# A change to a kernel

A Trainium2 kernel in Tile for eight cores. Each change is traced through the code before it is run; then its result is given, and at the end why.

## The inputs

From the reference program:

~~~python
kernel_name = 'mk_early_fusion_d1_tok_img768_r4_e32d27'
~~~

The reference program's inputs, by name, type and shape, before any split over the cores:

~~~text
x: bfloat16 [16, 3, 96, 96]
txt: bfloat16 [16, 32, 192]
L0_tok_W: bfloat16 [192, 768]
L0_tok_bias: bfloat16 [192]
L0_attn_qkv_w: bfloat16 [576, 192]
L0_attn_qkv_b: bfloat16 [576]
L0_attn_proj_w: bfloat16 [192, 192]
L0_attn_proj_b: bfloat16 [192]
L0_ffn_Wg: bfloat16 [192, 4]
L0_ffn_bg: bfloat16 [4]
L0_ffn_We: bfloat16 [4, 192, 8]
L0_ffn_be: bfloat16 [4, 8]
L0_ffn_W1: bfloat16 [4, 8, 192, 768]
L0_ffn_b1: bfloat16 [4, 8, 768]
L0_ffn_W2: bfloat16 [4, 8, 768, 192]
L0_ffn_b2: bfloat16 [4, 8, 192]
~~~

## The kernel

This version passes the check below.

~~~python
import concourse.bass as bass
from concourse import mybir
from concourse.masks import make_identity
from concourse.kernels.custom_comms.mesh import tile_mesh_allgather_device, tile_mesh_alltoall_device
BF = mybir.dt.bfloat16
F32 = mybir.dt.float32
ACT = mybir.ActivationFunctionType
ALU = mybir.AluOpType
AX = mybir.AxisListType
ALL = ("core_a", "core_b", "hbm")
GRP = [list(range(8))]
N = 68
def input_shard_spec():
    return {
        "x": (ALL, None, None, None),
        "txt": (ALL, None, None),
        "L0_ffn_We": (("core_a", "core_b"), None, None),
        "L0_ffn_be": (("core_a", "core_b"), None),
        "L0_ffn_W1": (("core_a", "core_b"), "hbm", None, None),
        "L0_ffn_b1": (("core_a", "core_b"), "hbm", None),
        "L0_ffn_W2": (("core_a", "core_b"), "hbm", None, None),
        "L0_ffn_b2": (("core_a", "core_b"), "hbm", None),
    }
def kernel(tc, ins, outs):
    nc = tc.nc
    ins = {k: v[tuple(slice(None) for _ in v.shape)] for k, v in ins.items()}
    out = outs[0][:, :, :]
    with tc.tile_pool(name="c", bufs=1) as cp:
        with tc.tile_pool(name="ps", bufs=1, space=bass.MemoryType.PSUM) as pp:
            env = _body(nc, tc, ins, out, cp, pp)
        with tc.tile_pool(name="ps2", bufs=1, space=bass.MemoryType.PSUM) as pp2, \
                tc.collective(replica_groups=GRP, shared_outs=env["shared"], sems=len(env["shared"])) as cc:
            _experts(dict(env, pp2=pp2, cc=cc))
def _body(nc, tc, ins, out, cp, pp):
    turn = [0, 0, None]
    def sm(shape, dt):
        k = turn[2]
        if k is None:
            k = turn[0]
            turn[0] ^= 1
        return pp.tile(shape, dt, name="sm", tag=f"sm{k}", bufs=2)
    def big(shape):
        k = turn[2]
        if k is None:
            k = turn[1]
            turn[1] ^= 1
        return pp.tile(shape, F32, name="big", tag=f"big{k}", bufs=1)
    x_sb = cp.tile([128, 2, 6, 96], BF, name="x_sb")
    tokw = cp.tile([96, 1792], BF, name="tokw")
    txb = cp.tile([96, 192], BF, name="txb")
    qw_in = cp.tile([96, 6, 192], BF, name="qw_in")
    wqkv = cp.tile([97, 2, 36, 32], BF, name="wqkv")
    pw_in = cp.tile([96, 2, 192], BF, name="pw_in")
    pwp = cp.tile([96, 2, 12, 32], BF, name="pwp")
    ident = cp.tile([128, 128], BF, name="ident")
    make_identity(nc, ident[:])
    nc.vector.memset(x_sb[:], 0.0)
    nc.vector.memset(txb[64:96], 0.0)
    nc.vector.memset(tokw[:, 1536:1792], 0.0)
    nc.sync.dma_start(out=tokw[:, 0:1536].rearrange("p (t k) -> p t k", t=2),
                      in_=ins["L0_tok_W"].rearrange("(t p) k -> p t k", p=96))
    for b in range(2):
        for c in range(3):
            for s in range(2):
                eng = nc.gpsimd if c == 2 else (nc.sync, nc.scalar)[s]
                eng.dma_start(out=x_sb[64 * s + 16 * c:64 * s + 16 * c + 16, b, :, 0:96 - 8 * s],
                              in_=ins["x"][b, c].rearrange("(ph pi) w -> pi ph w", pi=16)[:, :, 8 * s:96])
        if b == 0:
            nc.scalar.dma_start(out=txb[0:64], in_=ins["txt"].rearrange("b n c -> (b n) c"))
    nc.vector.memset(wqkv[:], 0.0)
    nc.vector.memset(wqkv[96:97, 1, 12:25, 16:17], 1.0)
    nc.vector.memset(pwp[:], 0.0)
    nc.sync.dma_start(out=qw_in[:], in_=ins["L0_attn_qkv_w"].rearrange("(t p) c -> p t c", p=96))
    with nc.allow_non_contiguous_dma(reason="small biases"):
        nc.scalar.dma_start(out=txb[64:65, :], in_=ins["L0_tok_bias"].unsqueeze(0))
        nc.sync.dma_start(out=wqkv[96:97, 1, :, 0:16], in_=ins["L0_attn_qkv_b"].rearrange("(o h d) -> o h d", o=1, d=16))
        nc.sync.dma_start(out=pw_in[:], in_=ins["L0_attn_proj_w"].rearrange("(t p) c -> p t c", p=96))
        last_dma = nc.sync.dma_start(out=pwp[:, :, 0, 16:17], in_=ins["L0_attn_proj_b"].rearrange("(t p o) -> p t o", p=96, o=1))
    nc.scalar.preload_act_table_set("natural_log_exp_and_others")
    sel = cp.tile([96, 2, N], BF, name="sel")
    nc.gpsimd.memset(sel[:], 0.0)
    for b in range(2):
        nc.gpsimd.affine_select(out=sel[32 * b:32 * b + 32, b], in_=sel[32 * b:32 * b + 32, b], compare_op=ALU.not_equal,
                                fill=1.0, base=36, pattern=[[-1, N]], channel_multiplier=1)
    sela = cp.tile([72, 2, N], BF, name="sela")
    nc.gpsimd.memset(sela[:], 0.0)
    for b in range(2):
        nc.gpsimd.tensor_copy(out=sela[:, b, 0:36], in_=ident[0:72, 36 * b:36 * b + 36])
    selb = cp.tile([96, 72], BF, name="selb")
    nc.vector.memset(selb[:], 0.0)
    nc.vector.memset(selb[64:65], 1.0)
    ones = cp.tile([128, 128], BF, name="ones")
    nc.vector.memset(ones[:], 1.0)
    bones = cp.tile([128, 4, 32], BF, name="bones")
    nc.vector.memset(bones[:], 0.0)
    for j in range(4):
        nc.vector.memset(bones[32 * j:32 * j + 32, j, :], 1.0)
    wpp = cp.tile([128, 3, 12, 32], BF, name="wpp")
    nc.vector.memset(wpp[:], 0.0)
    nident = cp.tile([N, N], BF, name="nident")
    nc.vector.tensor_scalar(out=nident[:], in0=ident[0:N, 0:N], scalar1=-1.0, scalar2=None, op0=ALU.mult)
    mxp, xms = [], []
    for b in range(2):
        t = cp.tile([N, 3, 4, 32], BF, name=f"mxp{b}")
        nc.vector.memset(t[:], 0.0)
        mxp.append(t)
        t = cp.tile([128, 2, N], BF, name=f"xm_{b}")
        xms.append(t)
    xl = cp.tile([128, 2, 2, 4], BF, name="xl")
    w1 = cp.tile([128, 4, 2, 768], BF, name="w1")
    w2 = cp.tile([128, 4, 6, 192], BF, name="w2")
    b1t = cp.tile([128, 4, 6], BF, name="b1t")
    b2t = cp.tile([128, 4, 192], BF, name="b2t")
    wr = cp.tile([128, 2, 13], BF, name="wr")
    nc.gpsimd.memset(wr[0:64, 1], 0.0)
    br = cp.tile([128, 13], BF, name="br")
    Wg, We, bg, be = ins["L0_ffn_Wg"], ins["L0_ffn_We"][0], ins["L0_ffn_bg"], ins["L0_ffn_be"][0]
    with tc.issue_after(last_dma.ins), nc.allow_non_contiguous_dma(reason="small router weights"):
        for e in range(0, 4, 2):
            nc.sync.dma_start(out=w1[:, e:e + 2, 0], in_=ins["L0_ffn_W1"][0, e:e + 2, 0:128].rearrange("e p m -> p e m"))
            for p in (0, 64):
                nc.sync.dma_start(out=w1[p:p + 64, e:e + 2, 1], in_=ins["L0_ffn_W1"][0, e:e + 2, 128:192].rearrange("e p m -> p e m"))
            nc.sync.dma_start(out=w2[:, e:e + 2], in_=ins["L0_ffn_W2"][0, e:e + 2].rearrange("e (p j) d -> p e j d", p=128))
        nc.sync.dma_start(out=b1t[:], in_=ins["L0_ffn_b1"][0].rearrange("e (p j) -> p e j", p=128))
        pid = nc.sync.partition_id()
        half = pid % 2
        other = (pid + 1) % 2
        g_own = pid // 2
        for k, p in ((0, 0), (1, 64)):
            r = slice(128 * k, 128 * k + 128 - p)
            nc.sync.dma_start(out=wr[p:128, k, 0:4], in_=Wg[r])
            nc.sync.dma_start(out=wr[p:128, k, 4:8], in_=We[r, bass.ds(half * 4, 4)])
            nc.sync.dma_start(out=wr[p:128, k, 8:12], in_=We[r, bass.ds(other * 4, 4)])
            nc.sync.dma_start(out=wr[p:128, k, 12:13], in_=Wg[r, bass.ds(g_own, 1)])
        nc.sync.dma_start(out=br[:, 0:4], in_=bg.unsqueeze(0).to_broadcast([128, 4]))
        nc.sync.dma_start(out=br[:, 4:8], in_=be[bass.ds(half * 4, 4)].unsqueeze(0).to_broadcast([128, 4]))
        nc.sync.dma_start(out=br[:, 8:12], in_=be[bass.ds(other * 4, 4)].unsqueeze(0).to_broadcast([128, 4]))
        nc.sync.dma_start(out=br[:, 12:13], in_=bg[bass.ds(g_own, 1)].unsqueeze(0).to_broadcast([128, 1]))
        nc.sync.dma_start(out=b2t[:].rearrange("p e d -> p (e d)"),
                          in_=ins["L0_ffn_b2"][0].rearrange("e d -> (e d)").unsqueeze(0).to_broadcast([128, 768]))
    b1f = cp.tile([128, 4, 6], F32, name="b1f")
    nc.gpsimd.tensor_copy(out=b1f[:], in_=b1t[:])
    identf = cp.tile([128, 72], F32, name="identf")
    nc.gpsimd.tensor_copy(out=identf[:], in_=ident[:, 0:72])
    identl = cp.tile([N, 8], F32, name="identl")
    nc.gpsimd.memset(identl[:], 0.0)
    nc.gpsimd.affine_select(out=identl[:], in_=identl[:], compare_op=ALU.not_equal, fill=1.0, base=-64,
                            pattern=[[-1, 8]], channel_multiplier=1)
    sel8 = cp.tile([8, 72], BF, name="sel8")
    nc.gpsimd.memset(sel8[:], 0.0)
    nc.gpsimd.affine_select(out=sel8[:], in_=sel8[:], compare_op=ALU.not_equal, fill=1.0, base=64,
                            pattern=[[-1, 72]], channel_multiplier=1)
    eps5 = cp.tile([128, 1], F32, name="eps5")
    nc.vector.memset(eps5[:], 1e-5)
    m10 = cp.tile([128, 1], F32, name="m10")
    nc.vector.memset(m10[:], -10.0)
    tiny = cp.tile([128, 1], F32, name="tiny")
    nc.vector.memset(tiny[:], 1e-30)
    nhalf = cp.tile([128, 1], F32, name="nhalf")
    nc.vector.memset(nhalf[:], -0.5)
    wtok = cp.tile([128, 8, 192], BF, name="wtok")
    for hf in range(2):
        ps = sm([128, 4, 192], BF)
        for q in range(4):
            pj = hf * 4 + q
            for t in range(2):
                for s in range(2):
                    o = 768 * t + 8 * s + pj
                    nc.tensor.transpose(out=ps[64 * s:64 * s + 64, q, 96 * t:96 * t + 96],
                                        in_=tokw[:, o:o + 1009:16], identity=ident[0:96, 0:96])
        if hf == 0:
            nc.vector.tensor_copy(out=wtok[:, 0:4], in_=ps[:])
        else:
            nc.scalar.copy(out=wtok[:, 4:8], in_=ps[:])
    for k in range(2):
        ps = sm([96, 6, 96], BF)
        for t in range(6):
            nc.tensor.transpose(out=ps[:, t], in_=qw_in[:, t, 96 * k:96 * k + 96], identity=ident[0:96, 0:96])
        dst = wqkv[0:96, k, :, 0:16]
        src = ps[:].rearrange("p t (h d) -> p (t h) d", d=16)
        if k == 0:
            nc.vector.tensor_copy(out=dst, in_=src)
        else:
            nc.scalar.copy(out=dst, in_=src)
    def proj_prep():
        nc.gpsimd.tensor_copy(out=pwp[:, :, :, 0:16], in_=pw_in[:].rearrange("p t (h d) -> p t h d", d=16))
        ps = sm([128, 3, 2, 96], BF)
        for g in range(3):
            for t in range(2):
                nc.tensor.transpose(out=ps[:, g, t], in_=pwp[:, t, 4 * g:4 * g + 4].rearrange("p h d -> p (h d)"),
                                    identity=ident[0:96, 0:96])
        nc.scalar.copy(out=wpp[:, :, :, 0:16], in_=ps[:].rearrange("p g t (h d) -> p g (t h) d", d=16))
    cnt_u = [0]
    last_exp = [None]
    def ut(shape, dt, name):
        cnt_u[0] += 1
        return cp.tile(shape, dt, name=f"{name}_u{cnt_u[0]}")
    def layernorm(h, n, pool, diag):
        st6 = ut([n, 6], F32, name="st6")
        nc.vector.bn_stats(out=st6[:], in_=h)
        st = ut([n, 2], F32, name="st2")
        nc.vector.bn_aggr(out=st[:], in_=st6[:])
        r = ut([n, 1], F32, name="rs_r")
        t = ut([n, 1], F32, name="rs_t")
        if pool:
            nc.vector.tensor_scalar(out=t[:], in0=st[:, 1:2], scalar1=1e-5, scalar2=None, op0=ALU.add)
            nc.gpsimd.tensor_tensor(out=r[:], in0=t[:], in1=nhalf[0:n], op=ALU.pow)
        else:
            nc.scalar.activation(t[:], st[:, 1:2], ACT.Ln, bias=eps5[0:n])
            nc.scalar.activation(r[:], t[:], ACT.Exp, scale=-0.5)
        hc = ut([n, 192], BF, name="hc")
        if not diag:
            nc.vector.tensor_scalar(out=hc[:], in0=h, scalar1=st[:, 0:1], scalar2=r[:], op0=ALU.subtract, op1=ALU.mult)
            return hc
        nc.vector.tensor_scalar(out=hc[:], in0=h, scalar1=st[:, 0:1], scalar2=None, op0=ALU.subtract)
        dg = ut([n, n], BF, name="dg")
        nc.vector.tensor_scalar(out=dg[:], in0=ident[0:n, 0:n], scalar1=r[:], scalar2=None, op0=ALU.mult)
        return hc, dg
    xT = ut([97, 2, 2, N], BF, name="xT")
    nc.gpsimd.memset(xT[96:97, 1], 1.0)
    def normalised(h, n, lo, hi, pool):
        hc, dg = layernorm(h, n, pool, True)
        ps = sm([96, 2, n], F32)
        for k in range(2):
            nc.tensor.matmul(ps[:, k], hc[:, 96 * k:96 * k + 96], dg[:], start=True, stop=True)
        nc.vector.tensor_copy(out=xT[0:96, :, :, lo:hi], in_=ps[:].rearrange("p k (b n) -> p k b n", b=2))
    turn[2] = 1
    normalised(txb[0:64], 64, 36, 68, True)
    turn[2] = 0
    x_pj = x_sb[:].rearrange("p b ph (pw k) -> p (b ph pw) k", k=16)
    hp = sm([72, 192], F32)
    nc.tensor.matmul(hp[:], selb[:], txb[:], start=True, stop=False)
    for pj in range(8):
        nc.tensor.matmul(hp[:], x_pj[:, :, pj], wtok[:, pj, :], start=False, stop=(pj == 7))
    normalised(hp[:], 72, 0, 36, False)
    h_hi = ut([72, 192], BF, name="h_hi")
    h_lo = ut([72, 192], BF, name="h_lo")
    nc.scalar.copy(out=h_hi[:], in_=hp[:])
    nc.vector.tensor_tensor(out=h_lo[:], in0=hp[:], in1=h_hi[:], op=ALU.subtract)
    qkb = ut([128, 2, 3, 2, N], BF, name="qk")
    for z in range(2):
        turn[2] = z
        ps = sm([128, 3, 2 * N], F32)
        for g in range(3):
            for k in range(2):
                nc.tensor.matmul(ps[:, g], wqkv[0:96 + k, k, 12 * z + 4 * g:12 * z + 4 * g + 4].rearrange("p h d -> p (h d)"),
                                 xT[0:96 + k, k].rearrange("p b n -> p (b n)"), start=(k == 0), stop=(k == 1))
        src = ps[:].rearrange("p g (b n) -> p g b n", b=2)
        if z == 0:
            nc.vector.tensor_copy(out=qkb[:, z], in_=src)
        else:
            nc.scalar.copy(out=qkb[:, z], in_=src)
    h1s = []
    for b in range(2):
        turn[2] = b
        qb, kb = qkb[:, 0, :, b], qkb[:, 1, :, b]
        v_ps = sm([N, 384], F32)
        for k in range(2):
            nc.tensor.matmul(v_ps[:], xT[0:96 + k, k, b], wqkv[0:96 + k, k, 24:36].rearrange("p h d -> p (h d)"),
                             start=(k == 0), stop=(k == 1))
        v = ut([N, 12, 32], BF, name="v")
        nc.scalar.copy(out=v[:].rearrange("p h d -> p (h d)"), in_=v_ps[:])
        def scores(lh, rh, jj, rows=16):
            t = big([128, 2, 512])
            for j2 in range(2):
                j = jj * 2 + j2
                for g in range(3):
                    nc.tensor.matmul(t[0:N, j2, g * N:(g + 1) * N], lh[32 * j:32 * j + rows, g, :],
                                     rh[32 * j:32 * j + rows, g, :], start=True, stop=True)
            return t[0:N, :, 0:3 * N].rearrange("p j (g m) -> p j g m", m=N)
        def attend(E):
            o_ps = sm([128, 2, 3 * N], F32)
            for j in range(4):
                nc.tensor.matmul(o_ps[32 * j:32 * j + 32, 1, :], ones[0:N, 0:32],
                                 E[:, j, :, :].rearrange("p g n -> p (g n)"), start=True, stop=True)
            for j in range(4):
                for g in range(3):
                    h = g * 4 + j
                    nc.tensor.matmul(o_ps[32 * j:32 * j + 32, 0, g * N:(g + 1) * N], v[:, h, :], E[:, j, g, :],
                                     start=True, stop=True)
            lz = ut([128, 3 * N], F32, name="lz")
            nc.scalar.activation(lz[:], o_ps[:, 1], ACT.Ln)
            rz = ut([128, 3 * N], F32, name="rz")
            last_exp[0] = nc.scalar.activation(rz[:], lz[:], ACT.Exp, scale=-1.0)
            o = ut([128, 3, N], BF, name="oT")
            nc.vector.tensor_tensor(out=o[:].rearrange("p g n -> p (g n)"), in0=o_ps[:, 0], in1=rz[:], op=ALU.mult)
            return o
        for jj in range(2):
            S = scores(qb, kb, jj)
            nc.vector.tensor_reduce(out=mxp[b][:, :, 2 * jj:2 * jj + 2, 16].rearrange("p g j -> p j g"), in_=S,
                                    op=ALU.max, axis=AX.X)
        mt = sm([128, 3, N], F32)
        for g in range(3):
            nc.tensor.matmul(mt[:, g], mxp[b][:, g].rearrange("p j d -> p (j d)"), nident[:], start=True, stop=True)
        q2 = ut([128, 3, N], BF, name="q2")
        nc.vector.tensor_tensor(out=q2[:], in0=mt[:], in1=qb, op=ALU.add)
        E1 = ut([N, 4, 3, N], BF, name="E1")
        for jj in range(2):
            ST = scores(kb, q2, jj, 17)
            nc.scalar.activation(E1[:, 2 * jj:2 * jj + 2], ST, ACT.Exp, scale=0.25)
        if b == 0:
            proj_prep()
        oT = attend(E1)
        pj_ps = sm([128, 3, N], F32)
        for go in range(3):
            for g in range(3):
                nc.tensor.matmul(pj_ps[:, go], wpp[:, g, 4 * go:4 * go + 4].rearrange("p h d -> p (h d)"), oT[:, g],
                                 start=(g == 0), stop=(g == 2))
        pjf = pj_ps[:].rearrange("p g n -> p (g n)")
        sq = ut([128, 3 * N], BF, name="sq")
        nc.scalar.activation(sq[:], pjf, ACT.Square)
        ss = sm([128, 3 * N], F32)
        nc.tensor.matmul(ss[:], bones[:].rearrange("p j d -> p (j d)"), sq[:], start=True, stop=True)
        ln2 = ut([128, 3 * N], F32, name="ln2")
        nc.scalar.activation(ln2[:], ss[:], ACT.Ln, bias=tiny[:])
        rn = ut([128, 3 * N], F32, name="rn")
        nc.scalar.activation(rn[:], ln2[:], ACT.Exp, scale=-0.5)
        sT = ut([128, 3, N], BF, name="sT")
        nc.vector.scalar_tensor_tensor(out=sT[:].rearrange("p g n -> p (g n)"), in0=rn[:], scalar=1e12, in1=pjf,
                                       op0=ALU.min, op1=ALU.mult)
        E2 = ut([N, 4, 3, N], BF, name="E2")
        for jj in range(2):
            S2 = scores(sT, sT, jj)
            X2 = ut([N, 2, 3, N], BF, name="X2")
            nc.scalar.activation(X2[:], S2, ACT.Exp, scale=10.0, bias=m10[0:N])
            nc.vector.scalar_tensor_tensor(out=E2[:, 2 * jj:2 * jj + 2].rearrange("p j g n -> p j (g n)"),
                                           in0=S2.rearrange("p j g n -> p j (g n)"), scalar=0.0,
                                           in1=X2[:].rearrange("p j g n -> p j (g n)"), op0=ALU.is_ge, op1=ALU.mult)
        o2T = attend(E2)
        p2 = sm([N, 192], F32)
        nc.tensor.matmul(p2[:], sel[:, b], txb[:], start=True, stop=False)
        nc.tensor.matmul(p2[:], sela[:, b], h_hi[:], start=False, stop=False)
        nc.tensor.matmul(p2[:], sela[:, b], h_lo[:], start=False, stop=False)
        for g in range(3):
            nc.tensor.matmul(p2[:], o2T[:, g], wpp[:, g, :, 0:16], start=False, stop=(g == 2))
        xn = layernorm(p2[:], N, True, False)
        h1 = cp.tile([N, 192], F32, name=f"h1_{b}")
        nc.scalar.copy(out=h1[:], in_=p2[:])
        h1s.append(h1)
        ps = sm([128, 2, N], BF)
        nc.tensor.transpose(out=ps[:, 0], in_=xn[:, 0:128], identity=ident[0:N, 0:N])
        for p in (0, 64):
            nc.tensor.transpose(out=ps[p:p + 64, 1], in_=xn[:, 128:192], identity=ident[0:N, 0:N])
        nc.vector.tensor_copy(out=xms[b][:, 0], in_=ps[:, 0])
        nc.scalar.copy(out=xms[b][:, 1], in_=ps[:, 1])
        nc.gpsimd.tensor_copy(out=xl[:, :, b], in_=xms[b][:, :, 64:68])
    turn[2] = None
    with tc.issue_after(last_exp[0].ins):
        nc.scalar.preload_act_table_set("gelu_and_others")
    Xs = [cp.tile([128, 2, 8, 64], BF, name=f"X_{b}") for b in range(2)]
    XL = cp.tile([128, 2, 8, 8], BF, name="XL")
    rec = [cp.tile([64, 8, 192], BF, name=f"rec{b}") for b in range(2)]
    recl = cp.tile([8, 8, 192], BF, name="recl")
    allo = [cp.tile([64 + 8 * b, 8, 192], BF, name=f"allo{b}") for b in range(2)]
    shared = [t[:] for t in (*Xs, XL, *rec, recl, *allo)]
    return locals()
def _experts(env):
    (nc, tc, cc, Xs, XL, rec, recl, allo, xms, xl, wr, br, w1, w2, b1f, b2t, ident, identf, identl, sel8, h1s, last_exp, pp2,
     ut, cp, out) = (env[k] for k in (
        "nc tc cc Xs XL rec recl allo xms xl wr br w1 w2 b1f b2t ident identf identl sel8 h1s last_exp pp2 "
        "ut cp out").split())
    sems = list(cc.sems)
    def send(dst, src, **pattern):
        s = sems.pop(0)
        inc = cc.remote_dma_broadcast_einops(dst, src, remote_sem=s, **pattern)
        cc.wait_inc(s, inc, acquire=[dst])
    selr = cp.tile([68, 2, 72], F32, name="selr")
    nc.gpsimd.memset(selr[:], 0.0)
    for bb in range(2):
        nc.gpsimd.tensor_copy(out=selr[:, bb, 64 + 4 * bb:68 + 4 * bb], in_=identl[:, 0:4])
    ring = [pp2.tile([128, 512], F32, name=f"bank{i}") for i in range(7)]
    rest = pp2.tile([128, 512], F32, name="rest")
    NT = 4
    hT = cp.tile([128, NT, 6, 576], BF, name="hT")
    acc = ut([128, 9, 192], F32, name="acc")
    snd = ut([128, 9, 192], BF, name="snd")
    nc.gpsimd.memset(acc[0:64, 8], 0.0)
    T0 = [0, 4]
    gate = [ut([128, 4 + b, 4], F32, name="gate") for b in range(2)]
    def logits(b):
        lp = rest[:, 0:13 * (4 + b)].rearrange("p (t c) -> p t c", c=13)
        for i in range(4):
            for k in range(2):
                nc.tensor.matmul(lp[:, i], Xs[b][:, k].rearrange("p r n -> p (r n)")[:, i:512:4], wr[:, k],
                                 start=(k == 0), stop=(k == 1))
        if b == 1:
            for k in range(2):
                nc.tensor.matmul(lp[64:128, 4], XL[:, k].rearrange("p r f -> p (r f)"), wr[:, k], start=(k == 0), stop=(k == 1))
        return lp
    def gates(b):
        t = 4 + b
        lp = logits(b)
        L = ut([128, t, 13], F32, name="L")
        if b == 1:
            nc.gpsimd.memset(L[0:64, 4], 0.0)
        nc.vector.tensor_tensor(out=L[:, 0:4], in0=lp[:, 0:4], in1=br[:].unsqueeze(1).to_broadcast([128, 4, 13]), op=ALU.add)
        if b == 1:
            nc.vector.tensor_tensor(out=L[64:128, 4], in0=lp[64:128, 4], in1=br[64:128], op=ALU.add)
        LE, LG, LO = L[:, :, 4:12], L[:, :, 0:4], L[:, :, 12]
        Z = ut([128, t, 9], F32, name="Z")
        emx = ut([128, t], F32, name="emx")
        nc.vector.tensor_reduce(out=emx[:], in_=LE, op=ALU.max, axis=AX.X)
        nc.vector.tensor_tensor(out=Z[:, :, 0:8], in0=LE, in1=emx[:].unsqueeze(2).to_broadcast([128, t, 8]), op=ALU.subtract)
        yield
        cg = ut([128, t, 4, 4], BF, name="cg")
        nc.vector.tensor_tensor(out=cg[:], in0=LG.unsqueeze(2).to_broadcast([128, t, 4, 4]),
                                in1=LG.unsqueeze(3).to_broadcast([128, t, 4, 4]), op=ALU.is_gt)
        cgc = ut([128, t, 4], F32, name="cgc")
        nc.vector.tensor_reduce(out=cgc[:], in_=cg[:], op=ALU.add, axis=AX.X)
        yield
        top = ut([128, t, 4], F32, name="top")
        nc.vector.scalar_tensor_tensor(out=top[:], in0=cgc[:], scalar=2.0, in1=LG, op0=ALU.is_lt, op1=ALU.mult)
        tsum = ut([128, t], F32, name="tsum")
        nc.vector.tensor_reduce(out=tsum[:], in_=top[:], op=ALU.add, axis=AX.X)
        nc.vector.scalar_tensor_tensor(out=Z[:, :, 8], in0=LO, scalar=2.0, in1=tsum[:], op0=ALU.mult, op1=ALU.subtract)
        yield
        T = ut([128, t, 9], F32, name="T")
        nc.scalar.activation(T[:], Z[:], ACT.Tanh, scale=0.5)
        cmp = ut([128, t, 8, 8], BF, name="cmp")
        nc.vector.tensor_tensor(out=cmp[:], in0=LE.unsqueeze(2).to_broadcast([128, t, 8, 8]),
                                in1=LE.unsqueeze(3).to_broadcast([128, t, 8, 8]), op=ALU.is_gt)
        yield
        cnt = ut([128, t, 8], F32, name="cnt")
        nc.vector.tensor_reduce(out=cnt[:], in_=cmp[:], op=ALU.add, axis=AX.X)
        yield
        og = ut([128, t, 4], F32, name="og")
        nc.vector.tensor_tensor(out=og[:], in0=LG, in1=LO.unsqueeze(2).to_broadcast([128, t, 4]), op=ALU.is_gt)
        ogc = ut([128, t], F32, name="ogc")
        nc.vector.tensor_reduce(out=ogc[:], in_=og[:], op=ALU.add, axis=AX.X)
        yield
        den = ut([128, t, 8], F32, name="den")
        nc.vector.tensor_scalar(out=den[:], in0=T[:, :, 0:8], scalar1=-1.0, scalar2=1.0, op0=ALU.mult, op1=ALU.add)
        rden = ut([128, t, 8], F32, name="rden")
        nc.vector.reciprocal(out=rden[:], in_=den[:])
        yield
        ex = ut([128, t, 8], F32, name="ex")
        nc.vector.scalar_tensor_tensor(out=ex[:], in0=T[:, :, 0:8], scalar=1.0, in1=rden[:], op0=ALU.add, op1=ALU.mult)
        es = ut([128, t, 8], F32, name="es")
        nc.vector.scalar_tensor_tensor(out=es[:], in0=cnt[:], scalar=4.0, in1=ex[:], op0=ALU.is_lt, op1=ALU.mult)
        ssum = ut([128, t], F32, name="ssum")
        nc.vector.tensor_reduce(out=ssum[:], in_=es[:], op=ALU.add, axis=AX.X)
        yield
        gg = ut([128, t], F32, name="gg")
        nc.vector.tensor_scalar(out=gg[:], in0=T[:, :, 8], scalar1=0.5, scalar2=0.5, op0=ALU.mult, op1=ALU.add)
        gg2 = ut([128, t], F32, name="gg2")
        nc.vector.scalar_tensor_tensor(out=gg2[:], in0=gg[:], scalar=1e-6, in1=gg[:], op0=ALU.is_ge, op1=ALU.mult)
        gg3 = ut([128, t], F32, name="gg3")
        nc.vector.scalar_tensor_tensor(out=gg3[:], in0=ogc[:], scalar=2.0, in1=gg2[:], op0=ALU.is_lt, op1=ALU.mult)
        yield
        rsum = ut([128, t], F32, name="rsum")
        nc.vector.reciprocal(out=rsum[:], in_=ssum[:])
        ge = ut([128, t, 4], F32, name="ge")
        nc.vector.tensor_tensor(out=ge[:], in0=es[:, :, 0:4], in1=rsum[:].unsqueeze(2).to_broadcast([128, t, 4]), op=ALU.mult)
        yield
        ge2 = ut([128, t, 4], F32, name="ge2")
        nc.vector.scalar_tensor_tensor(out=ge2[:], in0=ge[:], scalar=1e-6, in1=ge[:], op0=ALU.is_ge, op1=ALU.mult)
        nc.vector.tensor_tensor(out=gate[b][:], in0=ge2[:], in1=gg3[:].unsqueeze(2).to_broadcast([128, t, 4]), op=ALU.mult)
        yield
    lanes = [0, 0]
    events = []
    def put(t, fn):
        events.append((t, len(events), fn))
    SYNC = mybir.DependencyInfo(mybir.DependencyClass.Sync, mybir.DependencyReason.DATA)
    LAG = 600
    units = [0]
    def unit(make):
        bank = ring[units[0] % len(ring)][:]
        units[0] += 1
        parts, done = make(bank)
        fence = []
        t = lanes[0]
        for hf in range(2):
            if hf == 1:
                t = max(lanes[1], t + LAG)
            for i, (cols, lh, rh, o, need) in enumerate(parts[hf]):
                def go(lh=lh, rh=rh, o=o, need=need, st=(hf == 0 and i == 0), lead=(hf == 1 and i == 0),
                       sp=(hf == 1 and i == len(parts[1]) - 1), end=(hf == 0 and i == len(parts[0]) - 1)):
                    assert need is None or need in ready, need
                    m = nc.tensor.matmul(o, lh, rh, start=st, stop=sp)
                    if end:
                        n = nc.sync.nop()
                        tc.add_manual_dep(n.ins, m.ins.name, SYNC, reason="row tiles of one bank")
                        fence.append(n.ins.name)
                    if lead:
                        tc.add_manual_dep(m.ins, fence[0], SYNC, reason="row tiles of one bank")
                put(t, go)
                t += cols
            lanes[hf] = t
        put(t - 1, done)
    def full(fn):
        t = max(lanes)
        put(t, fn)
        lanes[0] = lanes[1] = t + 64
    def aside(fn):
        put(lanes[0], fn)
    ready = set()
    def w_first(r, e, k, j):
        return w1[r, e, k, :].rearrange("p (m j) -> p j m", j=6)[:, j]
    halves = [slice(0, 64), slice(64, 128)]
    def first(s, b, e, j):
        def make(bank):
            parts = [[(512, w_first(r, e, k, j), Xs[b][r, k].rearrange("p r (q i) -> p i (r q)", i=4), bank, None)
                      for k in ((0, 1) if h == j % 2 else (0,))] for h, r in enumerate(halves)]
            def done():
                nc.scalar.activation(hT[:, s % NT, j, 0:512], bank, ACT.Gelu, bias=b1f[:, e, j:j + 1])
                ready.add((s, j))
            return parts, done
        unit(make)
    def first_rest(s, e):
        def make(bank):
            parts = [[(64, w_first(r, e, k, j), XL[r, k].rearrange("p r f -> p (r f)"), bank[:, 64 * j:64 * j + 64], None)
                      for j in range(6) for k in ((0, 1) if h == j % 2 else (0,))] for h, r in enumerate(halves)]
            def done():
                for j in range(6):
                    nc.scalar.activation(hT[:, s % NT, j, 512:576], bank[:, 64 * j:64 * j + 64], ACT.Gelu, bias=b1f[:, e, j:j + 1])
                ready.add((s, 6))
            return parts, done
        unit(make)
    def second(s, b, e, i):
        lo, p0 = (128 * i, 0) if i < 4 else (448, 64)
        t = 4 * b + i
        def make(bank):
            yp = bank[:, 0:192]
            parts = [[(192, hT[r, s % NT, j, lo:lo + 128], w2[r, e, j], yp, (s, 6) if i == 4 and j == 0 else (s, j))
                      for j in range(6)] for r in halves]
            def done():
                def add(dst, src, f):
                    nc.vector.scalar_tensor_tensor(out=dst[p0:, t], in0=src, scalar=gate[b][p0:, i, f:f + 1], in1=acc[p0:, t],
                                                   op0=ALU.mult, op1=ALU.add)
                if e == 0:
                    nc.vector.tensor_scalar(out=acc[p0:, t], in0=yp[p0:], scalar1=gate[b][p0:, i, e:e + 1], scalar2=None, op0=ALU.mult)
                else:
                    add(acc if e < 3 else snd, yp[p0:], e)
                for f in ((0, 1), (2,), (3,), ())[e]:
                    add(acc, b2t[p0:, f], f)
            return parts, done
        unit(make)
    def residual(b):
        rows = 64 + 8 * b
        yo = rest[0:rows, 192:384]
        nc.tensor.matmul(yo, identf[0:64, 0:rows], h1s[b][0:64], start=True, stop=False)
        if b == 1:
            for bb in range(2):
                nc.tensor.matmul(yo, selr[:, bb], h1s[bb][:], start=False, stop=False)
    def give(b):
        send(rec[b][:], snd[:, 4 * b:4 * b + 4], rearrange="R (S a) b c -> S (a b) R c")
    def give_rest():
        send(recl[:], snd[64:128, 8], rearrange="R (S a) c -> S a R c")
    def collect(b):
        rows = 64 + 8 * b
        yo = rest[0:rows, 192:384]
        if b == 1:
            for r in range(8):
                nc.tensor.matmul(yo, sel8[:, 0:rows], recl[:, r], start=False, stop=False)
        for r in range(8):
            nc.tensor.matmul(yo, ident[0:64, 0:rows], rec[b][:, r], start=False, stop=(r == 7))
        fin = ut([rows, 192], BF, name="fin")
        nc.vector.tensor_copy(out=fin[:], in_=yo)
        send(allo[b][:], fin[:], repeat="R p f -> S p R f")
        if b == 1:
            ov = out.rearrange("(r b) n c -> b n r c", b=2)
            nc.sync.dma_start(out=ov[0, 0:64], in_=allo[0][0:64])
            nc.sync.dma_start(out=ov[1, 0:64], in_=allo[1][0:64])
            for bb in range(2):
                nc.scalar.dma_start(out=ov[bb, 64:68], in_=allo[b][64 + 4 * bb:68 + 4 * bb])
    chains = [gates(0), gates(1)]
    def step_chain(b, n=1):
        for _ in range(n):
            next(chains[b], None)
    steps = [(b, e) for b in range(2) for e in range(4)]
    todo = []
    for s, (b, e) in enumerate(steps):
        for j in range(6):
            if (s, j) == (0, 2):
                full(lambda: step_chain(0, 3))
            if (s, j) == (0, 5):
                aside(lambda: step_chain(0, 20))
            if (s, j) == (2, 0):
                full(lambda: step_chain(1))
            if s in (2, 3):
                aside(lambda: step_chain(1))
            first(s, b, e, j)
            if s == 5 and j == 3:
                full(lambda: (residual(0), collect(0)))
            if b == 1 and j == 1:
                first_rest(s, e)
            if s >= 2 and todo and (j or todo[0][0] < s - 1) and not (s == 7 and len(todo) == 1):
                u = todo.pop(0)
                second(*u)
                if u[2:] == (3, 3):
                    put(max(lanes), lambda: give(0))
        todo += [(s, b, e, i) for i in (range(4) if b == 0 else (4, 0, 1, 2, 3))]
    full(lambda: residual(1))
    for n, u in enumerate(todo):
        second(*u)
        if u[2:] == (3, 4):
            put(max(lanes) - 1, give_rest)
    put(max(lanes), lambda: give(1))
    full(lambda: collect(1))
    with tc.manual_schedule(engines={mybir.EngineType.PE, mybir.EngineType.Activation, mybir.EngineType.DVE, mybir.EngineType.SP,
                                     mybir.EngineType.Pool}), \
            tc.issue_after(last_exp[0].ins):
        for b in range(2):
            send(Xs[b][:], xms[b][:, :, 0:64], repeat="R p t n -> S p t R n")
        send(XL[:], xl[:].rearrange("p t b q -> p t (b q)"), repeat="R p t q -> S p t R q")
        for _, _, fn in sorted(events, key=lambda v: v[:2]):
            fn()
~~~

## The check

Each version is built for the chip and then run in the instruction-level simulator with its race detector on. The run must end, and the outputs must be finite and agree with the reference within bounds. A version can fail by a data race, a semaphore race, a deadlock, NaN or inf, wrong values, a read of memory that it has not written, or a refusal by the build. The simulator fills memory that was never written with NaN and refuses most reads of bytes that still belong to an earlier tile. Tile gives a tile its slot at its first write; tiles of one tag take their slots in the order in which the code first writes them, while other ready work may be reordered; a deadlock over slots is found when the kernel is built.

## Change 1, to the kernel above

~~~diff
--- before.py
+++ after.py
@@ -140,16 +140,10 @@
                           in_=ins["L0_ffn_b2"][0].rearrange("e d -> (e d)").unsqueeze(0).to_broadcast([128, 768]))
     b1f = cp.tile([128, 4, 6], F32, name="b1f")
     nc.gpsimd.tensor_copy(out=b1f[:], in_=b1t[:])
-    identf = cp.tile([128, 72], F32, name="identf")
-    nc.gpsimd.tensor_copy(out=identf[:], in_=ident[:, 0:72])
-    identl = cp.tile([N, 8], F32, name="identl")
-    nc.gpsimd.memset(identl[:], 0.0)
-    nc.gpsimd.affine_select(out=identl[:], in_=identl[:], compare_op=ALU.not_equal, fill=1.0, base=-64,
-                            pattern=[[-1, 8]], channel_multiplier=1)
-    sel8 = cp.tile([8, 72], BF, name="sel8")
+    sel8 = cp.tile([64, 128], BF, name="sel8")
     nc.gpsimd.memset(sel8[:], 0.0)
-    nc.gpsimd.affine_select(out=sel8[:], in_=sel8[:], compare_op=ALU.not_equal, fill=1.0, base=64,
-                            pattern=[[-1, 72]], channel_multiplier=1)
+    nc.gpsimd.affine_select(out=sel8[0:8], in_=sel8[0:8], compare_op=ALU.not_equal, fill=1.0, base=64,
+                            pattern=[[-1, 128]], channel_multiplier=1)
     eps5 = cp.tile([128, 1], F32, name="eps5")
     nc.vector.memset(eps5[:], 1e-5)
     m10 = cp.tile([128, 1], F32, name="m10")
@@ -344,36 +338,45 @@
         nc.vector.tensor_copy(out=xms[b][:, 0], in_=ps[:, 0])
         nc.scalar.copy(out=xms[b][:, 1], in_=ps[:, 1])
         nc.gpsimd.tensor_copy(out=xl[:, :, b], in_=xms[b][:, :, 64:68])
+        if b == 1:
+            for lh, n in ((o2T[:, 2], 3), (xms[b][:, 0], 5)):
+                for _ in range(n):
+                    wps = big([128, 2, 512])
+                    nc.tensor.matmul(wps[0:N, 0], lh, w1[:, 0, 0, 0:512], start=True, stop=True)
     turn[2] = None
     with tc.issue_after(last_exp[0].ins):
         nc.scalar.preload_act_table_set("gelu_and_others")
     Xs = [cp.tile([128, 2, 8, 64], BF, name=f"X_{b}") for b in range(2)]
     XL = cp.tile([128, 2, 8, 8], BF, name="XL")
     rec = [cp.tile([64, 8, 192], BF, name=f"rec{b}") for b in range(2)]
-    recl = cp.tile([8, 8, 192], BF, name="recl")
+    recl_t = cp.tile([64, 8, 192], BF, name="recl")
+    nc.gpsimd.memset(recl_t[:], 0.0)
+    recl = recl_t[0:8]
     allo = [cp.tile([64 + 8 * b, 8, 192], BF, name=f"allo{b}") for b in range(2)]
-    shared = [t[:] for t in (*Xs, XL, *rec, recl, *allo)]
+    shared = [t[:] for t in (*Xs, XL, *rec)] + [recl] + [t[:] for t in allo]
     return locals()
 def _experts(env):
-    (nc, tc, cc, Xs, XL, rec, recl, allo, xms, xl, wr, br, w1, w2, b1f, b2t, ident, identf, identl, sel8, h1s, last_exp, pp2,
+    (nc, tc, cc, Xs, XL, rec, recl, recl_t, allo, xms, xl, wr, br, w1, w2, b1f, b2t, ident, sel8, h1s, last_exp, pp2,
      ut, cp, out) = (env[k] for k in (
-        "nc tc cc Xs XL rec recl allo xms xl wr br w1 w2 b1f b2t ident identf identl sel8 h1s last_exp pp2 "
+        "nc tc cc Xs XL rec recl recl_t allo xms xl wr br w1 w2 b1f b2t ident sel8 h1s last_exp pp2 "
         "ut cp out").split())
     sems = list(cc.sems)
     def send(dst, src, **pattern):
         s = sems.pop(0)
         inc = cc.remote_dma_broadcast_einops(dst, src, remote_sem=s, **pattern)
         cc.wait_inc(s, inc, acquire=[dst])
-    selr = cp.tile([68, 2, 72], F32, name="selr")
-    nc.gpsimd.memset(selr[:], 0.0)
-    for bb in range(2):
-        nc.gpsimd.tensor_copy(out=selr[:, bb, 64 + 4 * bb:68 + 4 * bb], in_=identl[:, 0:4])
+    res1 = cp.tile([72, 192], F32, name="res1")
+    nc.gpsimd.tensor_copy(out=res1[0:64], in_=h1s[1][0:64])
+    nc.gpsimd.tensor_copy(out=res1[64:68], in_=h1s[0][64:68])
+    nc.sync.dma_start(out=res1[68:72], in_=h1s[1][64:68])
+    res = [h1s[0][0:64], res1[:]]
     ring = [pp2.tile([128, 512], F32, name=f"bank{i}") for i in range(7)]
     rest = pp2.tile([128, 512], F32, name="rest")
     NT = 4
     hT = cp.tile([128, NT, 6, 576], BF, name="hT")
     acc = ut([128, 9, 192], F32, name="acc")
     snd = ut([128, 9, 192], BF, name="snd")
+    bacc = ut([128, 4, 192], F32, name="bacc")
     nc.gpsimd.memset(acc[0:64, 8], 0.0)
     T0 = [0, 4]
     gate = [ut([128, 4 + b, 4], F32, name="gate") for b in range(2)]
@@ -455,6 +458,11 @@
         ge2 = ut([128, t, 4], F32, name="ge2")
         nc.vector.scalar_tensor_tensor(out=ge2[:], in0=ge[:], scalar=1e-6, in1=ge[:], op0=ALU.is_ge, op1=ALU.mult)
         nc.vector.tensor_tensor(out=gate[b][:], in0=ge2[:], in1=gg3[:].unsqueeze(2).to_broadcast([128, t, 4]), op=ALU.mult)
+        for i in range(4 - 4 * b):
+            pr = ut([128, 4, 192], F32, name="pr")
+            nc.gpsimd.tensor_tensor(out=pr[:], in0=b2t[:], in1=gate[b][:, i].unsqueeze(2).to_broadcast([128, 4, 192]), op=ALU.mult)
+            nc.gpsimd.tensor_tensor(out=pr[:, 0:2], in0=pr[:, 0:2], in1=pr[:, 2:4], op=ALU.add)
+            nc.gpsimd.tensor_tensor(out=bacc[:, i], in0=pr[:, 0], in1=pr[:, 1], op=ALU.add)
         yield
     lanes = [0, 0]
     events = []
@@ -463,18 +471,24 @@
     SYNC = mybir.DependencyInfo(mybir.DependencyClass.Sync, mybir.DependencyReason.DATA)
     LAG = 600
     units = [0]
+    load = [0, 0]
     def unit(make):
         bank = ring[units[0] % len(ring)][:]
         units[0] += 1
         parts, done = make(bank)
+        for hf in range(2):
+            load[hf] += sum(p[0] for p in parts[hf])
         fence = []
         t = lanes[0]
         for hf in range(2):
             if hf == 1:
+                if not parts[1]:
+                    break
                 t = max(lanes[1], t + LAG)
             for i, (cols, lh, rh, o, need) in enumerate(parts[hf]):
                 def go(lh=lh, rh=rh, o=o, need=need, st=(hf == 0 and i == 0), lead=(hf == 1 and i == 0),
-                       sp=(hf == 1 and i == len(parts[1]) - 1), end=(hf == 0 and i == len(parts[0]) - 1)):
+                       sp=(hf == int(len(parts[1]) > 0) and i == len(parts[hf]) - 1),
+                       end=(hf == 0 and len(parts[1]) > 0 and i == len(parts[0]) - 1)):
                     assert need is None or need in ready, need
                     m = nc.tensor.matmul(o, lh, rh, start=st, stop=sp)
                     if end:
@@ -499,8 +513,9 @@
     halves = [slice(0, 64), slice(64, 128)]
     def first(s, b, e, j):
         def make(bank):
+            last = int(load[0] > load[1])
             parts = [[(512, w_first(r, e, k, j), Xs[b][r, k].rearrange("p r (q i) -> p i (r q)", i=4), bank, None)
-                      for k in ((0, 1) if h == j % 2 else (0,))] for h, r in enumerate(halves)]
+                      for k in ((0, 1) if h == last else (0,))] for h, r in enumerate(halves)]
             def done():
                 nc.scalar.activation(hT[:, s % NT, j, 0:512], bank, ACT.Gelu, bias=b1f[:, e, j:j + 1])
                 ready.add((s, j))
@@ -531,49 +546,45 @@
                     nc.vector.tensor_scalar(out=acc[p0:, t], in0=yp[p0:], scalar1=gate[b][p0:, i, e:e + 1], scalar2=None, op0=ALU.mult)
                 else:
                     add(acc if e < 3 else snd, yp[p0:], e)
-                for f in ((0, 1), (2,), (3,), ())[e]:
-                    add(acc, b2t[p0:, f], f)
+                if b == 1:
+                    for f in ((0, 1), (2,), (3,), ())[e]:
+                        add(acc, b2t[p0:, f], f)
+                elif e == 2:
+                    nc.gpsimd.tensor_tensor(out=acc[:, t], in0=acc[:, t], in1=bacc[:, i], op=ALU.add)
             return parts, done
         unit(make)
-    def residual(b):
-        rows = 64 + 8 * b
-        yo = rest[0:rows, 192:384]
-        nc.tensor.matmul(yo, identf[0:64, 0:rows], h1s[b][0:64], start=True, stop=False)
-        if b == 1:
-            for bb in range(2):
-                nc.tensor.matmul(yo, selr[:, bb], h1s[bb][:], start=False, stop=False)
     def give(b):
         send(rec[b][:], snd[:, 4 * b:4 * b + 4], rearrange="R (S a) b c -> S (a b) R c")
     def give_rest():
-        send(recl[:], snd[64:128, 8], rearrange="R (S a) c -> S a R c")
+        send(recl, snd[64:128, 8], rearrange="R (S a) c -> S a R c")
     def collect(b):
-        rows = 64 + 8 * b
-        yo = rest[0:rows, 192:384]
-        if b == 1:
-            for r in range(8):
-                nc.tensor.matmul(yo, sel8[:, 0:rows], recl[:, r], start=False, stop=False)
-        for r in range(8):
-            nc.tensor.matmul(yo, ident[0:64, 0:rows], rec[b][:, r], start=False, stop=(r == 7))
-        fin = ut([rows, 192], BF, name="fin")
-        nc.vector.tensor_copy(out=fin[:], in_=yo)
-        send(allo[b][:], fin[:], repeat="R p f -> S p R f")
-        if b == 1:
-            ov = out.rearrange("(r b) n c -> b n r c", b=2)
-            nc.sync.dma_start(out=ov[0, 0:64], in_=allo[0][0:64])
-            nc.sync.dma_start(out=ov[1, 0:64], in_=allo[1][0:64])
-            for bb in range(2):
-                nc.scalar.dma_start(out=ov[bb, 64:68], in_=allo[b][64 + 4 * bb:68 + 4 * bb])
+        def make(bank):
+            yo = bank[:, 0:192]
+            parts = [[(192, sel8[:], recl_t[:, r], yo, None) for r in range(8) if b == 1], []]
+            parts[0] += [(192, ident[0:64], rec[b][:, r], yo, None) for r in range(8)]
+            def done():
+                rows = 64 + 8 * b
+                fin = ut([rows, 192], BF, name="fin")
+                nc.vector.tensor_tensor(out=fin[:], in0=yo[0:rows], in1=res[b], op=ALU.add)
+                send(allo[b][:], fin[:], repeat="R p f -> S p R f")
+                if b == 1:
+                    ov = out.rearrange("(r b) n c -> b n r c", b=2)
+                    nc.sync.dma_start(out=ov[0, 0:64], in_=allo[0][0:64])
+                    nc.sync.dma_start(out=ov[1, 0:64], in_=allo[1][0:64])
+                    for bb in range(2):
+                        nc.scalar.dma_start(out=ov[bb, 64:68], in_=allo[b][64 + 4 * bb:68 + 4 * bb])
+            return parts, done
+        unit(make)
     chains = [gates(0), gates(1)]
     def step_chain(b, n=1):
         for _ in range(n):
             next(chains[b], None)
     steps = [(b, e) for b in range(2) for e in range(4)]
     todo = []
+    full(lambda: step_chain(0, 3))
     for s, (b, e) in enumerate(steps):
         for j in range(6):
             if (s, j) == (0, 2):
-                full(lambda: step_chain(0, 3))
-            if (s, j) == (0, 5):
                 aside(lambda: step_chain(0, 20))
             if (s, j) == (2, 0):
                 full(lambda: step_chain(1))
@@ -581,22 +592,22 @@
                 aside(lambda: step_chain(1))
             first(s, b, e, j)
             if s == 5 and j == 3:
-                full(lambda: (residual(0), collect(0)))
+                collect(0)
             if b == 1 and j == 1:
                 first_rest(s, e)
-            if s >= 2 and todo and (j or todo[0][0] < s - 1) and not (s == 7 and len(todo) == 1):
+            if s >= 1 and todo and (j or todo[0][0] < s - 1) and not (s == 7 and len(todo) <= 2):
                 u = todo.pop(0)
                 second(*u)
                 if u[2:] == (3, 3):
                     put(max(lanes), lambda: give(0))
         todo += [(s, b, e, i) for i in (range(4) if b == 0 else (4, 0, 1, 2, 3))]
-    full(lambda: residual(1))
     for n, u in enumerate(todo):
         second(*u)
         if u[2:] == (3, 4):
-            put(max(lanes) - 1, give_rest)
+            put(max(lanes), give_rest)
     put(max(lanes), lambda: give(1))
-    full(lambda: collect(1))
+    lanes[:] = [max(lanes) + 1] * 2
+    collect(1)
     with tc.manual_schedule(engines={mybir.EngineType.PE, mybir.EngineType.Activation, mybir.EngineType.DVE, mybir.EngineType.SP,
                                      mybir.EngineType.Pool}), \
             tc.issue_after(last_exp[0].ins):
~~~

### Trace

1. Hunks in order:
 - `sel8` becomes [64,128]; `identf`, `identl` go.
 - Five matmuls are added for b==1 into `big` tiles (tag big1).
 - `recl` becomes rows 0:8 of `recl_t` [64,8,192], which is zeroed on Pool; the shared list is rebuilt.
 - `selr` becomes `res1` [72,192].
 - `bacc` and four `pr` tiles are added, filled on Pool.
 - `unit` gains `load` and tolerates an empty second half.
 - `first` picks the double half from `load`.
 - `second` takes the b==0 bias from `bacc`.
 - `residual` goes; `collect` becomes a unit on a ring bank.
 - The gate chain, the start of popping, the tail and the time of `give_rest` move.

2. `sel8`. The select runs on rows 0:8 with value 64 + p − n, so the ones fall at column 64+p, as before. Rows 8:64 stay zero by `memset(sel8[:])`. With `recl_t[:, r]` as [64,192], the product is [128,192]; rows 8:64 contribute 0 times 0, because `nc.gpsimd.memset(recl_t[:], 0.0)` writes them. No NaN enters.

3. Could that memset overwrite a peer's data in rows 0:8? It is traced in `_body`, before `tc.collective(... shared_outs=env["shared"])` opens, and `recl` is in that list. Peers also issue `give_rest` only near the end, after data from every core has arrived through Xs. How the collective forms its ready signal is not printed, but the memset is an ordinary tracked access to a listed buffer. The reader follows `cc.wait_inc(s, inc, acquire=[dst])`, whose rows overlap the [64] read.

4. Semaphores. The shared list has Xs 2, XL 1, rec 2, recl 1, allo 2 = 8. Sends: two Xs, XL, rec[0], allo[0], recl, rec[1], allo[1] = 8. Each pops its own, in the same traced order on all cores.

5. Warm-up matmuls. Output `wps[0:N, 0]` is [68,512] fp32 = 2048 bytes, one bank. lhs `o2T[:, 2]` and `xms[1][:, 0]` are [128,68]; rhs `w1[:, 0, 0, 0:512]` is [128,512], filled by a tracked DMA. Tag big1 has one slot, so each tile waits for the earlier release: first S2's ACT and DVE readers, then PE itself. Nothing reads the results. PSUM there stays 2·2 sm + 2·2 big = 8 banks.

6. `res1`. Formerly row 64+4bb+k received h1s[bb][64+k]. Now rows 64:68 take h1s[0][64:68] on the same partitions, and rows 68:72 take h1s[1][64:68] by an SBUF DMA of equal dtype from SP. All 72 rows are written before `in1=res[b]` reads them. The add has one PSUM input, legal for VectorE. Every use of `identf`, `identl` and `selr` sat in removed lines.

7. `bacc`. `pr` = b2t × gate is [128,4,192]; adding planes 0:2 with 2:4 and then plane 0 with 1 gives the four-expert sum. All operands are in SBUF, which Pool needs since it cannot reach PSUM (the Trainium skill's PSUM page). Each in-place step stays on its own partitions, and Tile orders it. For b==0, acc gets e=0, 1, 2, then `bacc`, and e=3 writes snd: the same total. For b==1 the old bias adds remain, and the loop `range(4 - 4 * b)` is empty.

8. Space. New SBUF is 12288 + 3072 + 768 + 112 bytes less about 900, near 15 KiB. The large old tiles come to roughly 145 KiB, so about 160 of 208.

9. Gate timing. The first three steps run at time 0; then lanes = 64. The remaining steps, asked 20 times, are set at (0,2). The chain has 11 yields, so it finishes there. Chain 1 gets 1 + 12 steps, enough, before s=5 uses gate[1].

10. Do early seconds meet `assert need in ready`? first(0,0): lane0 64→1088, lane1 1688→2200. `load` = 1024, 512, so first(0,1) doubles half 1: lane0 →1600, lane1 2200→3224. Alternation continues to first(0,5): lane0 4672, lane1 6296, done at 6295. first(1,0), (1,1) take lane0 to 6208. second(0) starts there; its j=5 matmul is at 7168, past 6295. j=4 was done at 5271, before 7008. The assertion holds.

11. Pops: s=1 to 4, four each at j=1..4; s=5, 6, five each at j=1..5; s=7, three at j=1..3, leaving two. The tail holds two of s=6 and five of s=7. After first(7,5), two seconds advance lane0 by 2304 before s=7's seconds start, beyond the usual lane gap of about 1700, so (7,5) is ready. hT slots: s and s−4 share one, and s−4's seconds end during stage s−3.

12. Ring reuse: is unit n's `done` traced before unit n+7 writes its bank? The six units between give at least about 4000 columns on lane0, against a gap near 1700. After that, PE waits for the reader through tile tracking, which also separates different row tiles in one bank. Within a unit the `nc.sync.nop()` fence stays, and half 1 starts at least LAG later.

13. `collect`. With parts[1] empty, the loop breaks; `sp` becomes hf==0 and last i; `end` is false, so no fence is left pending. `done` is at t−1, after the last matmul at t−192. start occurs once, on row tile 0:64 only. Its 1536 columns raise `load[0]`, and later firsts put the double on half 1.

14. Does `collect(0)` precede `give(0)`? give(0) is put at max(lanes) after (3,3), popped at s=4, j=4. collect(0) is at s=5, j=3; in between lane0 gains four or more firsts (512 to 1024 each), a first_rest of 576 and two seconds of 1152, over 5000, more than the gap. For collect(1), `give(1)` sits at max(lanes) and `lanes[:] = [max(lanes) + 1] * 2` places it later; `give_rest` is at or after its unit's done.

15. Queue cycles: Pool's bias add waits for DVE's e=2 add and precedes give(0); the e=3 add follows it. All trace orders agree with the dataflow, so none closes.

16. Weighing: no fault follows from the lines. The riskiest new access is the 64-row read of `recl_t`, closed by the full memset and the acquire on rows 0:8; next is the earlier `second`, closed by 7168 > 6295. The forecast is a pass.

Verdict before the run: it passes the check (chance of passing: 84 in 100).

### Result

The version passed the check.

## Why change 1 passed

A near version read memory that it had not written, or went out of bounds:

~~~text
concourse.bass_interp.WorkerFailure: Worker process crashed during simulation: 1 (exit code 1), 2 (exit code 1), 3 (exit code 1), 4 (exit code 1), 6 (exit code 1), 7 (exit code 1), 8 (exit code 1)
Worker 1 raised RuntimeError: Attempt to read data for sbuf tensor rec1_680 (id: 103) accessed memory that's uninitialized
(The other workers' errors are in this exception's `raised`, and on stderr.)
~~~

From that version to this one:

~~~diff
--- before.py
+++ after.py
@@ -607,4 +607,5 @@
             put(max(lanes), give_rest)
     put(max(lanes), lambda: give(1))
+    lanes[:] = [max(lanes) + 1] * 2
     collect(1)
     with tc.manual_schedule(engines={mybir.EngineType.PE, mybir.EngineType.Activation, mybir.EngineType.DVE, mybir.EngineType.SP,
~~~

The weakest spot is the order in which `give(1)` and the matmuls of `collect(1)` are issued. The code sorts events by `v[:2]`, so time decides and order of `put` only breaks ties. `give(1)` is placed at `max(lanes)`, but `collect` is now a unit, and `unit` begins at `t = lanes[0]`, the lane that runs ahead.

If the last `second` ends its first half at T, its second half starts no earlier than T + 600 and lasts 1152, so `max(lanes)` is at least T + 1752. Without the added line `collect(1)` starts at T. Its eight `recl_t` matmuls take 1536 columns, so reads of `rec[1]` come at T + 1536 and T + 1728, ahead of `give(1)`. `cc.wait_inc` makes later accesses of the acquired buffer wait, and these reads come before it, so they do not wait for the arrivals. The near version's message fits: it names `rec1_680` as uninitialized.

`lanes[:] = [max(lanes) + 1] * 2` puts every matmul of `collect(1)` after the send. The earlier kernel used `full(lambda: collect(1))`, placed at `max(lanes)` and, on the tie, after `give(1)`. The deciding rule comes from the code's event sort and from the settled meaning of `wait_inc`.

On a chip. No chip run of this version is shown, and a pass in the simulator leaves that open.

The trace in hindsight. The forecast was right. Step 14 decided it: it names `give(1)` at `max(lanes)` and the line that moves `collect(1)` later. Step 16 nevertheless ranked the `recl_t` read as riskiest.

Four steps hold false numbers. Step 1, "Five matmuls are added": the loop counts are 3 and 5, so eight. Step 10, "before 7008": the j=4 matmul stands at 6208 + 4·192 = 6976; 5271 still precedes it. Steps 11 and 12 put the lane gap near 1700: by the code's own arithmetic it is 2264 after first(1,3), up to 3288 after collect(0), and 2776 after first(7,5), which exceeds the 2304 of step 11. The assertion still holds, because the matmul that needs (7,5) stands at 2304 + 5·192 = 3264 past that point and (7,5) is done at 2775; step 12's 4000 still exceeds 3288. Step 12's words on tile tracking hold only through the reader: Tile gives two TensorE accesses to one bank of one tile queue order alone, and the wait for the reader is what separates the row tiles of units n and n+7.

The old-tile sum in step 8 and the "about 4000" columns in step 12 are estimates. The pass settles, for the build and the simulator, the doubts on the `recl_t` memset, the early seconds and the space.

To carry over. When a send and the reads of its buffer are placed by computed times, compare the first read's time with the send's. A step moved from the slowest lane's end to one that starts at the leading lane can be issued before the send it depends on.
